# Software-pipelined ordering of the final graph-attention phase on ScalarE and VectorE

A Trainium2 kernel in raw Bass, reviewed for correctness before it was run.

## The reference

~~~python
import numpy as np
import jax
import jax.numpy as jnp
def _softmax(x, axis=-1):
    return jax.nn.softmax(x, axis=axis)
def _gelu(x):
    return jax.nn.gelu(x, approximate=True)
def _silu(x):
    return jax.nn.silu(x)
def _sigmoid(x):
    return jax.nn.sigmoid(x)
def _layernorm(x, axis=-1, eps=1e-05):
    m = jnp.mean(x, axis=axis, keepdims=True)
    v = jnp.var(x, axis=axis, keepdims=True)
    return (x - m) / jnp.sqrt(v + eps)
def _scatter_add(tgt, idx, src, axis=0):
    return tgt.at[idx].add(src)
def _segment_sum(src, seg, n):
    return jax.ops.segment_sum(src, seg, n)
kernel_name = 'mk_adj_preln_d2_adj_r2_8a39d0'
def setup_inputs(seed: int=0):
    np.random.seed(seed)
    _w = jnp.asarray
    def _rec_inputs():
        import jax
        import jax.numpy as jnp
        _gk = jax.random.key(seed)
        x = -0.0002928 + 1 * jax.random.normal(jax.random.fold_in(_gk, 1), (32, 256, 256), jnp.float32)
        _a = jax.random.bernoulli(jax.random.fold_in(_gk, 2), 0.0625, (32, 256, 256))
        _a = jnp.logical_or(_a, jnp.swapaxes(_a, -1, -2))
        _a = jnp.logical_or(_a, jnp.eye(256, dtype=bool))
        adj = _a.astype(jnp.int32)
        return (x, adj)
    x, adj = _rec_inputs()
    def _L0_gnn_setup():
        import jax, jax.numpy as jnp
        import numpy as np
        L = 3
        D = 256
        B, N = (8, 512)
        EPS = 1e-05
        def layernorm(x, gamma, beta):
            mu = jnp.mean(x, axis=-1, keepdims=True)
            var = jnp.var(x, axis=-1, keepdims=True)
            return (x - mu) * jax.lax.rsqrt(var + EPS) * gamma + beta
        key = jax.random.key(seed)
        ks = jax.random.split(key, 12)
        s = 1.0 / np.sqrt(D)
        node_features = jax.random.normal(ks[0], (B, N, D), dtype=jnp.float32)
        adjacency_matrix = jax.random.randint(ks[1], (B, N, N), 0, 2, dtype=jnp.int32)
        return {'node_features': node_features, 'adjacency_matrix': adjacency_matrix, 'attn_w': jax.random.normal(ks[2], (L, 2 * D), dtype=jnp.float32) * (1.0 / np.sqrt(2 * D)), 'attn_b': jax.random.normal(ks[3], (L,), dtype=jnp.float32) * 0.01, 'W1': jax.random.normal(ks[4], (L, D, 4 * D), dtype=jnp.float32) * s, 'b1': jnp.zeros((L, 4 * D), dtype=jnp.float32), 'W2': jax.random.normal(ks[5], (L, 4 * D, D), dtype=jnp.float32) * (1.0 / np.sqrt(4 * D)), 'b2': jnp.zeros((L, D), dtype=jnp.float32), 'g1': jnp.ones((L, D), dtype=jnp.float32), 'beta1': jnp.zeros((L, D), dtype=jnp.float32), 'g2': jnp.ones((L, D), dtype=jnp.float32), 'beta2': jnp.zeros((L, D), dtype=jnp.float32)}
    _L0_gnn_all = _L0_gnn_setup()
    _L0_gnn_in = {k: v for k, v in _L0_gnn_all.items() if k in ('attn_w', 'attn_b', 'W1', 'b1', 'W2', 'b2', 'g1', 'beta1', 'g2', 'beta2')}
    del _L0_gnn_all
    def _L1_gnn_setup():
        import jax, jax.numpy as jnp
        import numpy as np
        ALPHA = 0.2
        K_NUM = 16
        NEG_INF = -9000000000000000.0
        key = jax.random.key(seed)
        k1, k2, k3, k4 = jax.random.split(key, 4)
        B, N, F_in, F_out = (4, 1024, 256, 256)
        h = jax.random.normal(k1, (B, N, F_in), dtype=jnp.float32)
        adj = jax.random.randint(k2, (B, N, N), 0, 2, dtype=jnp.int32)
        def xavier(k, shape, gain=1.414):
            fan_in, fan_out = (shape[0], shape[1])
            bound = gain * np.sqrt(6.0 / (fan_in + fan_out))
            return jax.random.uniform(k, shape, jnp.float32, -bound, bound)
        W = xavier(k3, (F_in, F_out))
        a = xavier(k4, (2 * F_out, 1))
        return {'h': h, 'adj': adj, 'W': W, 'a': a}
    _L1_gnn_all = _L1_gnn_setup()
    _L1_gnn_in = {k: v for k, v in _L1_gnn_all.items() if k in ('W', 'a')}
    del _L1_gnn_all
    return {'x': x, 'adj': adj, 'L0_gnn_attn_w': _L0_gnn_in['attn_w'], 'L0_gnn_attn_b': _L0_gnn_in['attn_b'], 'L0_gnn_W1': _L0_gnn_in['W1'], 'L0_gnn_b1': _L0_gnn_in['b1'], 'L0_gnn_W2': _L0_gnn_in['W2'], 'L0_gnn_b2': _L0_gnn_in['b2'], 'L0_gnn_g1': _L0_gnn_in['g1'], 'L0_gnn_beta1': _L0_gnn_in['beta1'], 'L0_gnn_g2': _L0_gnn_in['g2'], 'L0_gnn_beta2': _L0_gnn_in['beta2'], 'L1_gnn_W': _L1_gnn_in['W'], 'L1_gnn_a': _L1_gnn_in['a']}
def reference(x, adj, L0_gnn_attn_w, L0_gnn_attn_b, L0_gnn_W1, L0_gnn_b1, L0_gnn_W2, L0_gnn_b2, L0_gnn_g1, L0_gnn_beta1, L0_gnn_g2, L0_gnn_beta2, L1_gnn_W, L1_gnn_a):
    import jax
    import jax.numpy as jnp
    def _L0_gnn_ref(node_features, adjacency_matrix, attn_w, attn_b, W1, b1, W2, b2, g1, beta1, g2, beta2):
        import jax, jax.numpy as jnp
        import numpy as np
        L = 3
        D = 256
        B, N = (8, 512)
        EPS = 1e-05
        def layernorm(x, gamma, beta):
            mu = jnp.mean(x, axis=-1, keepdims=True)
            var = jnp.var(x, axis=-1, keepdims=True)
            return (x - mu) * jax.lax.rsqrt(var + EPS) * gamma + beta
        n = adjacency_matrix.shape[-1]
        mask = adjacency_matrix.astype(jnp.float32) + jnp.eye(n, dtype=jnp.float32) > 0
        x = node_features
        d = x.shape[-1]
        for l in range(attn_w.shape[0]):
            si = x @ attn_w[l, :d]
            sj = x @ attn_w[l, d:]
            scores = si[:, :, None] + sj[:, None, :] + attn_b[l]
            scores = jnp.where(scores >= 0, scores, 0.2 * scores)
            scores = jnp.where(mask, scores, -jnp.inf)
            attn = jax.nn.softmax(scores, axis=-1)
            agg = jnp.einsum('bij,bjd->bid', attn, x)
            h = layernorm(x + agg, g1[l], beta1[l])
            ff = jax.nn.gelu(h @ W1[l] + b1[l], approximate=False) @ W2[l] + b2[l]
            x = layernorm(h + ff, g2[l], beta2[l])
        return x
    def _L1_gnn_ref(h, adj, W, a):
        import jax, jax.numpy as jnp
        import numpy as np
        ALPHA = 0.2
        K_NUM = 16
        NEG_INF = -9000000000000000.0
        F_out = W.shape[1]
        Wh = jnp.einsum('bnf,fo->bno', h, W)
        a1, a2 = (a[:F_out, 0], a[F_out:, 0])
        e_src = Wh @ a1
        e_dst = Wh @ a2
        e = e_src[:, :, None] + e_dst[:, None, :]
        e = jnp.where(e > 0, e, ALPHA * e)
        e = jnp.where(adj > 0, e, NEG_INF)
        attention = jax.nn.softmax(e, axis=2)
        topk_vals = jax.lax.top_k(attention, K_NUM)[0]
        kth = topk_vals[:, :, -1:]
        attention = jnp.where(attention < kth, 0.0, attention)
        h_prime = jnp.einsum('bij,bjo->bio', attention, Wh)
        return jax.nn.elu(h_prime)
    h = jnp.maximum(_layernorm(x, axis=-1), 0.0)
    x = x + _L0_gnn_ref(h, adj, L0_gnn_attn_w, L0_gnn_attn_b, L0_gnn_W1, L0_gnn_b1, L0_gnn_W2, L0_gnn_b2, L0_gnn_g1, L0_gnn_beta1, L0_gnn_g2, L0_gnn_beta2)
    h = jnp.maximum(_layernorm(x, axis=-1), 0.0)
    x = x + _L1_gnn_ref(h, adj, L1_gnn_W, L1_gnn_a)
    return x
_drawn_inputs = setup_inputs
def setup_inputs(seed=0):
    import zlib
    import numpy as np
    out = dict(_drawn_inputs(seed))
    spreads = {'L0_gnn_b1': (0.0, 0.1),
     'L0_gnn_b2': (0.0, 0.1),
     'L0_gnn_g1': (1.0, 0.2),
     'L0_gnn_beta1': (0.0, 0.1),
     'L0_gnn_g2': (1.0, 0.2),
     'L0_gnn_beta2': (0.0, 0.1)}
    factors = {'L0_gnn_attn_b': 180.025}
    for name, (base, spread) in spreads.items():
        noise = np.random.default_rng([zlib.crc32(name.encode()), seed]).standard_normal(out[name].shape)
        drawn = base * np.exp(spread * noise) if base else spread * noise
        out[name] = jnp.asarray(drawn.astype(out[name].dtype))
    for name, factor in factors.items():
        out[name] = (out[name] * factor).astype(out[name].dtype)
    return out
~~~

## The kernel before

This version passed the check below.

Parts that the change does not touch are left out, as marked.

~~~python
import concourse.bass as bass
from concourse import mybir
from contextlib import ExitStack
def gnn_adjacency_kernel(nc, x, adj, vectors, attn_b, w1, b1, w2, w_out, a_out, neg_mask, out):
    F32 = mybir.dt.float32
    F32R = mybir.dt.float32r
    BF16 = mybir.dt.bfloat16
    I32 = mybir.dt.int32
    ALU = mybir.AluOpType
    ACT = mybir.ActivationFunctionType
    AX = mybir.AxisListType
    P = 128
    BATCH, N, D = x.shape
    LAYERS, HIDDEN = w1.shape[0], w1.shape[2]
    GRAPHS = 2
    GROUPS = BATCH // GRAPHS
    NB = N // P
    KB = D // P
    TILES = GRAPHS * NB
    FB = HIDDEN // P
    TOK = TILES * P
    UNITS = LAYERS * GROUPS
    EPS = 1e-5
    SLOPE = 0.2
    TOP = 16
    DMA = 16
    VEC = ("w_src", "w_dst", "gamma1", "beta1", "b2", "gamma2", "beta2")
    NV = len(VEC)
# ... lines 29 to 34 left out
    with ctx:
        def sb(name, shape, dt):
            return ctx.enter_context(nc.sbuf_tensor(name, shape, dt))
        def sem(name):
            return ctx.enter_context(nc.semaphore(name))
# ... lines 40 to 79 left out
        mask_dram = nc.dram_tensor("mask_store", [GROUPS, P, TILES * N], BF16, kind="Internal").ap()
        z_ps = ctx.enter_context(nc.psum_tensor("z_ps", [P, 2, TOK], F32))
        y_ps = ctx.enter_context(nc.psum_tensor("y_ps", [P, TILES, D], F32))
        s_ps = ctx.enter_context(nc.psum_tensor("s_ps", [P, TILES, D], F32))
        t_ps = ctx.enter_context(nc.psum_tensor("t_ps", [P, 2, TOK], F32))
# ... lines 85 to 173 left out
        CHUNKS = 4
        NORMS_IN = GROUPS
        def norm1_index(u):
            return NORMS_IN + (0 if isinstance(u, int) and u == 0 else 2 * u - 1)
        def norm2_index(t):
            last = isinstance(t, int) and t == UNITS - 1
            return NORMS_IN + 2 * t + (1 if last else 2)
        def norm3_index(d):
# ... lines 182 to 188 left out
        def _(sp):
# ... lines 190 to 215 left out
            def load_mask(u):
                slot = u % 2
                g = u % GROUPS
                if not (isinstance(u, int) and u == 0):
                    wait_alone(sp, mask_loaded, DMA * u)
                if not (isinstance(u, int) and u < 2):
                    wait_alone(sp, scores_done, u - 1)
                sp.dma_start(mask[:, bass.ds(slot, 1), :, :].rearrange("p s c n -> p (s c n)"),
                             mask_dram[bass.ds(g, 1), :, :].rearrange("g p n -> (g p) n")
                             ).then_inc(mask_loaded, DMA)
            def load_weights(l, k):
# ... lines 227 to 229 left out
                else:
# ... lines 231 to 233 left out
                    dst = w_raw[:, k % 2, :].rearrange("p (f d) -> p f d", f=4)
                if not (isinstance(l, int) and l == 0 and k < 2):
                    wait_alone(sp, w_split, CHUNKS * l + k - 1)
                sp.dma_start(dst, src).then_inc(w_loaded[k % 2], DMA)
# ... lines 238 to 258 left out
            def load_again(d, slot):
                if isinstance(d, int) and d < 2:
                    wait_alone(sp, w_split, CHUNKS * LAYERS)
                    wait_alone(sp, res2_done, 2 * UNITS)
# ... lines 263 to 288 left out
        def _(pool):
# ... lines 290 to 302 left out
            def attend(u):
                wait_alone(pool, x_ready, u + 1)
                if not (isinstance(u, int) and u == 0):
                    wait_alone(pool, agg_done, u)
                nc.gpsimd.tensor_copy(x_hi[:, :, :], unit_state(u)).then_inc(x_hi_done, 1)
# ... lines 308 to 328 left out
            def step(l, t, l_next=None, l_after=None):
                if l_next is not None:
                    gather_scale(l_next, t + 1)
                if l_after is not None:
                    attend(t + 2)
                if l_next is not None:
                    gather_bias(l_next, t + 1)
                feed_scale(l, t)
            with pool.Fori(0, GROUPS) as g:
                root(g)
            attend(0)
            gather_scale(0, 0)
            gather_bias(0, 0)
            attend(1)
            with pool.Fori(0, LAYERS - 1) as l:
                with pool.Fori(0, GROUPS) as g:
                    t = l * GROUPS + g
                    step(l, t, (t + 1) // GROUPS, (t + 2) // GROUPS)
            last, t0 = LAYERS - 1, (LAYERS - 1) * GROUPS
            with pool.Fori(0, GROUPS - 2) as g:
                step(last, t0 + g, last, last)
            step(last, UNITS - 2, last)
            step(last, UNITS - 1)
            def add_input(d, slot, k):
                wait_alone(pool, xin_loaded[slot], DMA * (k + 1))
                nc.gpsimd.tensor_tensor(unit_state(d), unit_state(d),
                                        w_raw[:, slot, :].rearrange("p (c d) -> p c d", c=TILES),
                                        ALU.add).then_inc(x1_done, 1)
            def final_mask(d, slot, k):
                wait_alone(pool, adj2_loaded[slot], DMA * (k + 1))
                wait_alone(pool, scores_done, UNITS + d - 1)
                nc.gpsimd.tensor_scalar(mask[:, slot, :, :], h_bias[:, slot, :, :].bitcast(I32),
                                        0.0, 1.0, ALU.is_gt, ALU.subtract).then_inc(mask3_done, 1)
            def add_result(d, slot):
                wait_alone(pool, elu_done, d + 1)
                nc.gpsimd.tensor_tensor(unit_state(d), unit_state(d), elu[slot], ALU.add
                                        ).then_inc(out_ready, 1)
            def final_step(k, p):
                last = isinstance(k, int) and k == GROUPS - 1
                if not last:
                    root(norm3_index(k + 1))
                    final_mask(k + 1, 1 - p, (k + 1) // 2)
                if not (isinstance(k, int) and k == 0):
                    add_result(k - 1, 1 - p)
                if not (isinstance(k, int) and k + 2 >= GROUPS):
                    add_input(k + 2, p, (k + 2) // 2)
            add_input(0, 0, 0)
            root(norm3_index(0))
            final_mask(0, 0, 0)
            add_input(1, 1, 0)
            final_step(0, 0)
            with pool.Fori(0, GROUPS // 2 - 2) as i:
                final_step(2 * i + 1, 1)
                final_step(2 * i + 2, 0)
            final_step(GROUPS - 3, 1)
            final_step(GROUPS - 2, 0)
            final_step(GROUPS - 1, 1)
            add_result(GROUPS - 1, 1)
        @block.scalar
        def _(act):
            def unit_state(u):
                return state[:, bass.ds(u % GROUPS, 1), :, :].rearrange("p g c d -> p (g c d)")
            with act.Fori(0, GROUPS) as g:
                act.wait_ge(in_normed, g + 1)
                nc.scalar.activation(unit_state(g), unit_state(g), ACT.Relu).then_inc(x_ready, 1)
            def edge_scores(u):
                act.wait_ge(scores_done, u + 1)
                act.wait_ge(src_done, u + 1)
                if not (isinstance(u, int) and u == 0):
                    act.wait_ge(pt_done, u)
                for c in range(TILES):
                    ins = nc.scalar.activation(prob[:, c, :], s_ps[:, c, :], ACT.Identity,
                                               bias=src_b[:, c:c + 1])
                ins.then_inc(edges_done, 1)
            def exps(u):
                act.wait_ge(max_done, u + 1)
                for c in range(TILES):
                    ins = nc.scalar.activation(prob[:, c, :], prob[:, c, :], ACT.Exp,
                                               bias=neg_max[:, c:c + 1],
                                               accum_out=row_sum[:, c:c + 1])
                ins.then_inc(exp_done, 1)
            def transposed_hi(u):
                if not (isinstance(u, int) and u == 0):
                    act.wait_ge(agg_done, u)
                act.wait_ge(pt_done, u + 1)
                for b in range(GRAPHS):
                    nc.scalar.activation(pt_hi[:, b, :, :].rearrange("p j i -> p (j i)"),
                                         t_ps[:, b, :], ACT.Copy).then_inc(pt_hi_done, 1)
            def h_hi(v, func=ACT.Copy, base=0):
                if not base:
                    if not (isinstance(v, int) and v == 0):
                        act.wait_ge(z_done, FB * v)
                act.wait_ge(ht_done, v + base + 1)
                for k in range(KB):
                    nc.scalar.activation(ht_hi[:, k, :], t_ps[:, k, :], func).then_inc(ht_hi_done, 1)
            def gelu(l, t, f):
                act.wait_ge(z_done, FB * t + f + 1)
                if f >= 2:
                    act.wait_ge(g_split, FB * t + f - 1)
                nc.scalar.activation(g_raw[:, f % 2, :], z_ps[:, f % 2, :], ACT.Gelu,
                                     bias=b1_col[:, bass.ds(l * FB + f, 1)]).then_inc(g_done, 1)
                act.wait_ge(g_done, FB * t + f + 1)
                nc.scalar.activation(gt_hi[:, f, :], g_raw[:, f % 2, :], ACT.Copy
                                     ).then_inc(g_hi_done, 1)
            def split_weights(l):
                for k in range(CHUNKS):
                    act.wait_ge(w_loaded[k % 2], DMA * (2 * l + k // 2 + 1))
                    nc.scalar.activation(weight_chunk(True, k), w_raw[:, k % 2, :], ACT.Copy
                                         ).then_inc(w_hi_done, 1)
            def step(l, t, gathers=True, attends=True):
                for f in range(FB):
                    if f == 2 and gathers:
                        transposed_hi(t + 1)
                    gelu(l, t, f)
                if attends:
                    edge_scores(t + 2)
                    exps(t + 2)
                if gathers:
                    h_hi(t + 1)
            edge_scores(0)
            exps(0)
            transposed_hi(0)
            h_hi(0)
            edge_scores(1)
            exps(1)
            with act.Fori(0, LAYERS - 1) as l:
                split_weights(l)
                with act.Fori(0, GROUPS) as g:
                    step(l, l * GROUPS + g)
            last, t0 = LAYERS - 1, (LAYERS - 1) * GROUPS
            split_weights(last)
            with act.Fori(0, GROUPS - 2) as g:
                step(last, t0 + g)
            step(last, UNITS - 2, attends=False)
            step(last, UNITS - 1, gathers=False, attends=False)
            act.wait_ge(wo_loaded, 2 * DMA)
            nc.scalar.activation(wo_hi[:, 0:KB * D], g_raw[:, 0, :], ACT.Copy
                                 ).then_inc(wo_hi_done, 1)
            def project_hi(d, p):
                for b in range(2):
                    act.wait_ge(wh_done, 2 * d + b + 1)
                    nc.scalar.activation(wh_hi[p][:, 2 * b:2 * b + 2, :],
                                         y_ps[:, 2 * b:2 * b + 2, :], ACT.Copy
                                         ).then_inc(wh_hi_done, 1)
            def elu_parts(d, p):
                act.wait_ge(agg_done, UNITS + d + 1)
                act.wait_ge(neg_inv_done, d + 1)
                if not (isinstance(d, int) and d < 2):
                    act.wait_ge(out_ready, d - 1)
                for c in range(TILES):
                    nc.scalar.activation(elu[p][:, c, :], agg_ps[:, c, :], ACT.Relu,
                                         scale=neg_inv[:, c:c + 1]).then_inc(neg_part, 1)
                for c in range(TILES):
                    ins = nc.scalar.activation(agg_ps[:, c, :], agg_ps[:, c, :], ACT.Relu,
                                               scale=row_inv[:, c:c + 1])
                ins.then_inc(pos_part, 1)
                act.wait_ge(neg_part, TILES * (d + 1))
                nc.scalar.activation(elu[p], elu[p], ACT.Exp, scale=-1.0).then_inc(elu_exp, 1)
            def final_step(k, p):
                exps(UNITS + k)
                if not (isinstance(k, int) and k == GROUPS - 1):
                    h_hi(k + 1, ACT.Relu, UNITS)
                    project_hi(k + 1, 1 - p)
                transposed_hi(UNITS + k)
                if not (isinstance(k, int) and k == GROUPS - 1):
                    edge_scores(UNITS + k + 1)
                elu_parts(k, p)
            h_hi(0, ACT.Relu, UNITS)
            project_hi(0, 0)
            edge_scores(UNITS)
            final_steps(act, final_step)
        @block.tensor
        def _(pe):
            def split_product(out_ap, pairs, first=True, last=True):
                for n, (l_hi, l_lo, r_hi, r_lo) in enumerate(pairs):
                    nc.tensor.matmul(out_ap, l_hi, r_hi, start=(first and n == 0), stop=False)
                    nc.tensor.matmul(out_ap, l_hi, r_lo, start=False, stop=False)
                    ins = nc.tensor.matmul(out_ap, l_lo, r_hi, start=False,
                                           stop=(last and n == len(pairs) - 1))
                return ins
            def scores(u, slot=None):
                if slot is None:
                    pe.wait_ge(mask_loaded, DMA * (u + 1))
                    slot = u % 2
                pe.wait_ge(dst_done, u + 1)
                for c in range(TILES):
                    first = c // NB * NB
                    nc.tensor.matmul(s_ps[:, c, :], neg_diag[:, :],
                                     mask[:, bass.ds(slot, 1), c, :].rearrange("p s n -> p (s n)"),
                                     start=True, stop=False)
                    for j in range(NB):
                        cols = s_ps[:, c, j * P:(j + 1) * P]
                        for part in (dst_hi, dst_lo):
                            ins = nc.tensor.matmul(
                                cols, part[:, first + j:first + j + 1].to_broadcast([P, P]),
                                ident_r[:, :], start=False,
                                stop=(part is dst_lo and j == NB - 1))
                ins.then_inc(scores_done, 1)
            def transpose_prob(u, ready):
                pe.wait_ge(ready[0], ready[1])
                for b in range(GRAPHS):
                    for j in range(NB):
                        for i in range(NB):
                            at = j * N + i * P
                            ins = nc.tensor.transpose(t_ps[:, b, at:at + P],
                                                      prob[:, b * NB + i, j * P:(j + 1) * P],
                                                      ident[:, :])
                ins.then_inc(pt_done, 1)
            def aggregate(u, to=s_ps, feat_hi=x_hi, feat_lo=x_lo):
                pe.wait_ge(pt_split, GRAPHS * (u + 1))
                pe.wait_ge(x_split, u + 1)
                for b in range(GRAPHS):
                    for i in range(NB):
                        at = slice(i * P, (i + 1) * P)
                        ins = split_product(to[:, b * NB + i, :],
                                            [(pt_hi[:, b, j, at], pt_lo[:, b, j, at],
                                              feat_hi[:, b * NB + j, :], feat_lo[:, b * NB + j, :])
                                             for j in range(NB)])
                ins.then_inc(agg_done, 1)
            def transpose_h(ready):
                pe.wait_ge(ready[0], ready[1])
                for k in range(KB):
                    for c in range(TILES):
                        ins = nc.tensor.transpose(t_ps[:, k, c * P:(c + 1) * P],
                                                  h[:, c, k * P:(k + 1) * P], ident[:, :])
                ins.then_inc(ht_done, 1)
            def expand(t, f):
                if f == 0:
                    pe.wait_ge(ht_split, KB * (t + 1))
                if f >= 2:
                    pe.wait_ge(g_done, FB * t + f - 1)
                at = slice(f * P, (f + 1) * P)
                split_product(z_ps[:, f % 2, :],
                              [(w1_hi[:, k, at], w1_lo[:, k, at], ht_hi[:, k, :], ht_lo[:, k, :])
                               for k in range(KB)]).then_inc(z_done, 1)
            def contract(t, c):
                at = slice(c * P, (c + 1) * P)
                for f in range(FB):
                    if c == 0:
                        pe.wait_ge(g_split, FB * t + f + 1)
                    pairs = [(gt_hi[:, f, at], gt_lo[:, f, at], w2_hi[:, f, :], w2_lo[:, f, :])]
                    ins = split_product(y_ps[:, c, :], pairs, f == 0, f == FB - 1)
                if c % 2:
                    ins.then_inc(y_done, 1)
            def step(t, gathers=True, attends=True):
                for f in range(FB):
                    if f == 2 and gathers:
                        transpose_prob(t + 1, (exp_done, t + 2))
                    if f == 4 and gathers:
                        aggregate(t + 1)
                    expand(t, f)
                if attends:
                    pe.wait_ge(res1_done, t + 2)
                    scores(t + 2)
                contract(t, 0)
                contract(t, 1)
                contract(t, 2)
                if gathers:
                    transpose_h((h_done, t + 2))
                contract(t, 3)
            pe.wait_ge(ident_set, 3)
            scores(0)
            transpose_prob(0, (exp_done, 1))
            aggregate(0)
            pe.wait_ge(pt_split, GRAPHS)
            transpose_h((h_done, 1))
            pe.wait_ge(res1_done, 1)
            scores(1)
            with pe.Fori(0, LAYERS - 1) as l:
                wait_alone(pe, w_split, CHUNKS * (l + 1))
                with pe.Fori(0, GROUPS) as g:
                    step(l * GROUPS + g)
            t0 = (LAYERS - 1) * GROUPS
            pe.wait_ge(w_split, CHUNKS * LAYERS)
            with pe.Fori(0, GROUPS - 2) as g:
                step(t0 + g)
            step(UNITS - 2, attends=False)
            step(UNITS - 1, gathers=False, attends=False)
            def project(d):
                pe.wait_ge(ht_split, KB * (UNITS + d + 1))
                if not (isinstance(d, int) and d == 0):
                    pe.wait_ge(dst_done, UNITS + d)
                    pe.wait_ge(x_split, UNITS + d)
                for c in range(TILES):
                    at = slice(c * P, (c + 1) * P)
                    ins = split_product(y_ps[:, c, :],
                                        [(ht_hi[:, k, at], ht_lo[:, k, at],
                                          wo_hi[:, k * D:(k + 1) * D],
                                          wo_lo[:, k * D:(k + 1) * D]) for k in range(KB)])
                    if c % 2:
                        ins.then_inc(wh_done, 1)
            def final_scores(d, p):
                pe.wait_ge(mask3_done, d + 1)
                scores(UNITS + d, p)
            def final_step(k, p):
                more = not (isinstance(k, int) and k == GROUPS - 1)
                if more:
                    pe.wait_ge(pt_split, GRAPHS * (UNITS + k))
                    transpose_h((norm3_done, k + 2))
                    project(k + 1)
                    pe.wait_ge(ht_split, KB * (UNITS + k + 2))
                transpose_prob(UNITS + k, (kept_done, k + 1))
                if more:
                    final_scores(k + 1, 1 - p)
                aggregate(UNITS + k, agg_ps, wh_hi[p], wh_lo[p])
            pe.wait_ge(wo_split, 1)
            transpose_h((norm3_done, 1))
            project(0)
            final_scores(0, 0)
            final_steps(pe, final_step)
        @block.vector
        def _(dve):
            def unit_state(u):
                return state[:, bass.ds(u % GROUPS, 1), :, :].rearrange("p g c d -> p (g c) d")
            def tile_state(u, c):
                return state[:, bass.ds(u % GROUPS, 1), c, :].rearrange("p g d -> p (g d)")
            def moments(n, rows):
                for c in range(TILES):
                    ins = nc.vector.bn_stats(stats[:, c, :], rows(c))
                ins.then_inc(stats_done, 1)
                wait_alone(dve, stats_done, n + 1)
                for c in range(TILES):
                    ins = nc.vector.bn_aggr(mean_var[:, c, :], stats[:, c, :])
                ins.then_inc(aggr_done, 1)
            def normalise(n, rows, to, done):
                dve.wait_ge(rstd_done, n + 1)
                for c in range(TILES):
# ... lines 656 to 705 left out
            def source_scores(l, u):
                dve.wait_ge(x_ready, u + 1)
                if not (isinstance(u, int) and u == 0):
                    dve.wait_ge(pt_done, u)
                node_products(lambda c: tile_state(u, c), 0, layer_row(l, "w_src"))
# ... lines 711 to 734 left out
            def residual1(u):
                dve.wait_ge(agg_done, u + 1)
                dve.wait_ge(inv_done, u + 1)
                if not (isinstance(u, int) and u == 0):
                    dve.wait_ge(h_bias_done, u)
                    dve.wait_ge(ht_done, u)
# ... lines 741 to 749 left out
                normalise(norm1_index(u), lambda c: h[:, c, :], lambda c: h[:, c, :], norm1_done)
            def h_low(v):
                for k in range(KB):
                    dve.wait_ge(ht_hi_done, KB * v + k + 1)
                    nc.vector.tensor_tensor(ht_lo[:, k, :], t_ps[:, k, :],
                                            ht_hi[:, k, :].bitcast(F32), ALU.subtract
                                            ).then_inc(ht_split, 1)
            def feed_low(t, f):
                dve.wait_ge(g_hi_done, FB * t + f + 1)
                nc.vector.tensor_tensor(gt_lo[:, f, :], g_raw[:, f % 2, :],
                                        gt_hi[:, f, :].bitcast(F32), ALU.subtract
                                        ).then_inc(g_split, 1)
            def residual2(t, b):
                dve.wait_ge(y_done, 2 * t + b + 1)
                dve.wait_ge(h_bias_done, t + 1)
                rows = state[:, bass.ds(t % GROUPS, 1), 2 * b:2 * b + 2, :].rearrange(
                    "p g c d -> p (g c) d")
                hb = h_bias[:, bass.ds(t % 2, 1), 2 * b:2 * b + 2, :].rearrange(
                    "p s c d -> p (s c) d")
                nc.vector.tensor_tensor(rows, y_ps[:, 2 * b:2 * b + 2, :], hb, ALU.add
                                        ).then_inc(res2_done, 1)
            def norm2_moments(t):
                wait_alone(dve, res2_done, 2 * (t + 1))
                moments(norm2_index(t), lambda c: tile_state(t, c))
            def norm2(t):
                normalise(norm2_index(t), lambda c: tile_state(t, c), lambda c: tile_state(t, c),
                          norm2_done)
            def split_weights(l):
                for k in range(CHUNKS):
                    dve.wait_ge(w_hi_done, CHUNKS * l + k + 1)
                    nc.vector.tensor_tensor(weight_chunk(False, k), w_raw[:, k % 2, :],
                                            weight_chunk(True, k).bitcast(F32), ALU.subtract
                                            ).then_inc(w_split, 1)
            def step(t, gathers=True, l_after=None):
                for f in range(FB):
                    if gathers:
                        if f == 2:
                            transposed_low(t + 1)
                            invert(t + 1)
                        if f == 5:
                            residual1(t + 1)
                        if f == 6:
                            norm1_moments(t + 1)
                    if l_after is not None:
                        if f == 3:
                            source_scores(l_after, t + 2)
                        if f == 4:
                            target_scores(l_after, t + 2)
                    feed_low(t, f)
                if gathers:
                    norm1(t + 1)
                if l_after is not None:
                    row_max(t + 2)
                residual2(t, 0)
                if gathers:
                    h_low(t + 1)
                residual2(t, 1)
                norm2_moments(t)
                if l_after is not None:
                    x_low(t + 2)
                norm2(t)
            def attend(u):
                source_scores(0, u)
                target_scores(0, u)
                row_max(u)
                x_low(u)
            attend(0)
            transposed_low(0)
            invert(0)
            residual1(0)
            norm1_moments(0)
            norm1(0)
            h_low(0)
            attend(1)
            with dve.Fori(0, LAYERS - 1) as l:
                split_weights(l)
                with dve.Fori(0, GROUPS) as g:
                    t = l * GROUPS + g
                    step(t, l_after=(t + 2) // GROUPS)
            last, t0 = LAYERS - 1, (LAYERS - 1) * GROUPS
            split_weights(last)
            with dve.Fori(0, GROUPS - 2) as g:
                step(t0 + g, l_after=last)
            step(UNITS - 2)
            step(UNITS - 1, gathers=False)
            dve.wait_ge(wo_hi_done, 1)
            nc.vector.tensor_tensor(wo_lo[:, 0:KB * D], g_raw[:, 0, :],
                                    wo_hi[:, 0:KB * D].bitcast(F32), ALU.subtract
                                    ).then_inc(wo_split, 1)
            def norm3_moments(d):
                wait_alone(dve, x1_done, d + 1)
                moments(norm3_index(d), lambda c: tile_state(d, c))
            def norm3(d):
                dve.wait_ge(ht_done, UNITS + d)
                normalise(norm3_index(d), lambda c: tile_state(d, c), lambda c: h[:, c, :],
                          norm3_done)
            def relu_low(d):
                for k in range(KB):
                    dve.wait_ge(ht_hi_done, KB * (UNITS + d) + k + 1)
                    nc.vector.scalar_tensor_tensor(ht_lo[:, k, :], t_ps[:, k, :], 0.0,
                                                   ht_hi[:, k, :].bitcast(F32), ALU.max,
                                                   ALU.subtract).then_inc(ht_split, 1)
            def project_low(d, p):
                for b in range(2):
                    dve.wait_ge(wh_hi_done, 2 * d + b + 1)
                    ins = nc.vector.tensor_tensor(
                        wh_lo[p][:, 2 * b:2 * b + 2, :], y_ps[:, 2 * b:2 * b + 2, :],
                        wh_hi[p][:, 2 * b:2 * b + 2, :].bitcast(F32), ALU.subtract)
                ins.then_inc(x_split, 1)
            def top_eight(d):
                for c in range(TILES):
                    ins = nc.vector.max(top8[:, c, :], prob[:, c, :])
                ins.then_inc(top8_done, 1)
                wait_alone(dve, top8_done, d + 1)
                for c in range(TILES):
                    ins = nc.vector.match_replace(rest[:, c, :], top8[:, c, :], prob[:, c, :], -1.0)
                ins.then_inc(replaced, 1)
            def keep_top(d):
                wait_alone(dve, replaced, d + 1)
                for c in range(TILES):
                    ins = nc.vector.max(next8[:, c, :], rest[:, c, :])
                ins.then_inc(next8_done, 1)
                dve.wait_ge(next8_done, d + 1)
                kth = TOP - 8 - 1
                for c in range(TILES):
                    ins = nc.vector.scalar_tensor_tensor(prob[:, c, :], prob[:, c, :],
                                                         next8[:, c, kth:kth + 1], prob[:, c, :],
                                                         ALU.is_ge, ALU.mult)
                ins.then_inc(kept_done, 1)
            def join_parts(d, p):
                dve.wait_ge(pos_part, d + 1)
                dve.wait_ge(elu_exp, d + 1)
                for b in range(2):
                    at = slice(2 * b, 2 * b + 2)
                    ins = nc.vector.scalar_tensor_tensor(elu[p][:, at, :], elu[p][:, at, :], -1.0,
                                                         agg_ps[:, at, :], ALU.add, ALU.add)
                ins.then_inc(elu_done, 1)
            def project_scores(d):
                dve.wait_ge(wh_done, 2 * d + 2)
                node_products(lambda c: y_ps[:, c, :], 0, vec[:, 0, 0, :], wh_unused)
                ins = node_products(lambda c: y_ps[:, c, :], 1, vec[:, 0, 1, :], wh_unused)
                node_scores_end(UNITS + d, ins, None)
            rest = g_raw[:, :, :].rearrange("p s (c n) -> p (s c) n", n=N)
            dve.wait_ge(wo_loaded, 2 * DMA)
            norm3_moments(0)
            norm3(0)
            relu_low(0)
            project_low(0, 0)
            project_scores(0)
            def final_step(k, p):
                u = UNITS + k
                more = not (isinstance(k, int) and k == GROUPS - 1)
                if more:
                    norm3_moments(k + 1)
                row_max(u)
                if not (isinstance(k, int) and k == 0):
                    join_parts(k - 1, 1 - p)
                if more:
                    norm3(k + 1)
                invert(u)
                dve.wait_ge(inv_done, u + 1)
                nc.vector.tensor_scalar(neg_inv[:, :], row_inv[:, :], -1.0, None, ALU.mult
                                        ).then_inc(neg_inv_done, 1)
                top_eight(k)
                if more:
                    relu_low(k + 1)
                keep_top(k)
                if more:
                    project_low(k + 1, 1 - p)
                    project_scores(k + 1)
                transposed_low(u)
            final_steps(dve, final_step)
            join_parts(GROUPS - 1, 1)
def kernel(**inputs):
    import numpy as np
    import concourse.bacc as bacc
    from concourse import mybir as mb
    from concourse.bass_utils import run_bass_kernel_spmd
    get = {k: np.ascontiguousarray(v) for k, v in inputs.items()}
    layers, d2 = get["L0_gnn_attn_w"].shape
    d = d2 // 2
    w = get["L0_gnn_attn_w"]
    vectors = np.stack([w[:, :d], w[:, d:], get["L0_gnn_g1"], get["L0_gnn_beta1"], get["L0_gnn_b2"],
                        get["L0_gnn_g2"], get["L0_gnn_beta2"]], axis=1).reshape(-1)
    b1 = get["L0_gnn_b1"]
    b1_cols = b1.reshape(layers, -1, 128).transpose(2, 0, 1).reshape(128, -1)
    eye = np.eye(128, dtype=np.float32)
    arrays = {
        "x": get["x"], "adj": get["adj"], "vectors": vectors, "attn_b": get["L0_gnn_attn_b"],
        "w1": get["L0_gnn_W1"], "b1": b1_cols, "w2": get["L0_gnn_W2"], "w_out": get["L1_gnn_W"],
        "a_out": get["L1_gnn_a"].reshape(-1),
        "diagonals": np.concatenate([eye, eye * np.float32(9e15)], axis=1),
    }
    nc = bacc.Bacc("TRN2", target_bir_lowering=False, num_devices=1)
    arrays = {f"in_{k}": np.ascontiguousarray(v) for k, v in arrays.items()}
    args = [nc.dram_tensor(k, a.shape, mb.dt.from_np(a.dtype), kind="ExternalInput").ap()
            for k, a in arrays.items()]
    out = nc.dram_tensor("out_x", get["x"].shape, mb.dt.float32, kind="ExternalOutput").ap()
    gnn_adjacency_kernel(nc, *args, out)
    r = run_bass_kernel_spmd(nc, [arrays], core_ids=[0])
    return r.results[0]["out_x"]
~~~

## The change

The last phase runs one attention layer with top-16 selection over 16 groups, and each compute engine has its own `final_step`. The change delays ScalarE's ELU work by one step, so `elu_parts(k - 1, 1 - p)` runs inside step k after `h_hi(k + 1, ...)`, and the last group's ELU runs after the loop. On VectorE, `norm3`, `top_eight` and `relu_low` move ahead of `join_parts` and `invert`. The next group's normalisation and transpose, and the first half of the top-k search, can then proceed without waiting for the previous group's ELU.

~~~diff
--- before.py
+++ after.py
@@ -484,20 +484,24 @@
                 ins.then_inc(pos_part, 1)
                 act.wait_ge(neg_part, TILES * (d + 1))
                 nc.scalar.activation(elu[p], elu[p], ACT.Exp, scale=-1.0).then_inc(elu_exp, 1)
             def final_step(k, p):
+                more = not (isinstance(k, int) and k == GROUPS - 1)
                 exps(UNITS + k)
-                if not (isinstance(k, int) and k == GROUPS - 1):
+                if more:
                     h_hi(k + 1, ACT.Relu, UNITS)
+                if not (isinstance(k, int) and k == 0):
+                    elu_parts(k - 1, 1 - p)
+                if more:
                     project_hi(k + 1, 1 - p)
                 transposed_hi(UNITS + k)
-                if not (isinstance(k, int) and k == GROUPS - 1):
+                if more:
                     edge_scores(UNITS + k + 1)
-                elu_parts(k, p)
             h_hi(0, ACT.Relu, UNITS)
             project_hi(0, 0)
             edge_scores(UNITS)
             final_steps(act, final_step)
+            elu_parts(GROUPS - 1, 1)
         @block.tensor
         def _(pe):
             def split_product(out_ap, pairs, first=True, last=True):
                 for n, (l_hi, l_lo, r_hi, r_lo) in enumerate(pairs):
@@ -901,19 +905,19 @@
                 more = not (isinstance(k, int) and k == GROUPS - 1)
                 if more:
                     norm3_moments(k + 1)
                 row_max(u)
+                if more:
+                    norm3(k + 1)
+                top_eight(k)
+                if more:
+                    relu_low(k + 1)
                 if not (isinstance(k, int) and k == 0):
                     join_parts(k - 1, 1 - p)
-                if more:
-                    norm3(k + 1)
                 invert(u)
                 dve.wait_ge(inv_done, u + 1)
                 nc.vector.tensor_scalar(neg_inv[:, :], row_inv[:, :], -1.0, None, ALU.mult
                                         ).then_inc(neg_inv_done, 1)
-                top_eight(k)
-                if more:
-                    relu_low(k + 1)
                 keep_top(k)
                 if more:
                     project_low(k + 1, 1 - p)
                     project_scores(k + 1)
~~~

## The check

The check is the build for the chip, then a run in the instruction-level simulator with its race detector on. The run must end, and the outputs must be finite and agree with the reference within bounds. The ways it can end:

A. it passes
B. a data race: two accesses to the same memory (SBUF, PSUM or DRAM) that nothing orders, a PSUM bank conflict among them
C. a semaphore race: a wait that different increments can meet, or an increment or clear that is not ordered with a wait and can change what the wait sees
D. deadlock or hang: instructions wait on each other for ever, whether the build finds the cycle, the simulator stops, or the run times out
E. NaN or inf turns up in an output or on the way
F. wrong values: finite, but they differ from the reference by more than the check allows
G. a read of memory that was never written or still holds another tile's data, or an access out of bounds
H. the build refuses the kernel: no space, an operand or instruction that the hardware rules do not allow, or a check of the builder such as low-precision accumulation
I. the chip stops the program with an error

## The review, before the run

Sizes: BATCH 32 gives GROUPS = 16, TILES = 4, UNITS = 48, KB = 2.

**`prob`, ScalarE writes against VectorE reads.** `exps(UNITS + k)` rewrites `prob[:, c, :]` in place, after `act.wait_ge(max_done, u + 1)`, and signals `exp_done`. `top_eight(k)` reads the same `prob[:, c, :]`, first in `nc.vector.max` and then in `match_replace`. It contains no wait on ScalarE; its only wait is `top8_done`, which VectorE itself increments.

In the old order `invert(u)` stood before `top_eight(k)`. Its body is not shown, but it consumes `row_sum`, which `exps` accumulates. In the old final phase no other call between `row_max(u)` and `top_eight(k)` could follow `exps(u)`, so `invert` must carry the `exp_done` wait. The change puts `top_eight(k)` ahead of `invert(u)`.

The remaining paths by which `exps(48 + k)` could reach VectorE before `top_eight(k)` are these:
- `row_max(u)` produces `max_done`, which `exps` waits for, so it is upstream.
- `norm3(k + 1)` waits for `ht_done` at 48 + k + 1. PE reaches that count with the `transpose_h` of group k, in step k-1 or in the prologue for k = 0.
- `rstd_done` for group k+1 follows Pool's `root` and VectorE's own moments. It has no link to `exps`.
- `relu_low(k + 1)` waits for `ht_hi_done`, which ScalarE increments after `exps(48 + k)` in program order. That would order the two, but the call stands after `top_eight(k)`.
- `join_parts` and `invert` now come later still.

No edge remains. At k = 0 VectorE need not have seen `exp_done` reach 49 when it scans `prob`. At k = 15 `more` is false, so `top_eight` directly follows `row_max`, and `max_done` releases ScalarE at the same moment.

The Trainium skill's "ScalarE: Activation LUTs" gives about 280 ns + 0.833 ns per element for an ACTIVATE with a pointer bias. That is about 0.49 µs per 256-wide tile and about 2 µs for four. At k = 15 VectorE begins reading tile 0 at once, so there the accesses really overlap. Besides the race, the eight maxima could be taken from unexponentiated scores.

**Second doubt, `out_ready`.** `elu_parts` skips its wait only for `isinstance(d, int) and d < 2`. With the call now at `k - 1`, the first looped step (k = 1) passes a non-integer d equal to 0 and emits `act.wait_ge(out_ready, d - 1)`, a wait for -1. Formerly the smallest looped value was d = 1, a wait for 0. A signed compare passes; an unsigned one would hang. It is reached on ScalarE in step 1, after step 0's unordered `prob` accesses.

**`row_inv`, `neg_inv`.** `elu_parts(k - 1)` now reads them during step k. `join_parts(k - 1)` waits for `pos_part` and `elu_exp` and precedes `invert(u)`, so they are not overwritten early. Safe.

**`row_sum`.** `exps(48 + k + 1)` waits for `max_done` from the next `row_max`. That follows `dve.wait_ge(inv_done, u + 1)`, so the earlier inversion has finished. Safe.

**`agg_ps`.** The next `aggregate` waits for `pt_split` from `transposed_low(u)`, which VectorE issues after `join_parts(k - 1)`. Both ELU passes are finished by then. Safe.

**`elu` buffers.** Slot `1 - p` matches d = k-1 on ScalarE and VectorE. The epilogue uses slot 1 for group 15. Apart from the -1 threshold, the wait for `add_result(d - 2)` is right.

**Counts.** `elu_parts` runs for d = 0 to 15 once each, in order. `neg_part` reaches 4(d + 1), and `pos_part` and `elu_exp` reach d + 1, matching the waits.

**Cycles.** `relu_low(k + 1)` needs `h_hi(k + 1)`, which precedes `elu_parts(k - 1)` on ScalarE. `h_hi` needs PE's `transpose_h`, which needs `norm3(k + 1)`, already issued. Apart from the -1 wait, there is no deadlock.

**Shapes, dtypes and operand rules** are unchanged.

The place that deserves the least trust is `top_eight(k)` ahead of `invert(u)`.

Chances: A 3%, B 86%, C 1%, D 5%, E 1%, F 2%, G 0.5%, H 1%, I 0.5%.

Forecast: B

## The result

The version failed with a data race.

~~~text
RaceCondition: Single-core race (core 0)
WRITE(prob) without proper synchronization with prior op READ(prob) which is DVE instruction #3033, but this WRITE is only synchronized with DVE instructions through #3028.
Prior Instruction I-3776 : DVE Max out=[dt.float32@top8_set:[[32, 128], [1, 8]]] in=[dt.float32@prob_set:[[1024, 128], [1, 256]]] 
Current Instruction I-1254 : ACT Activation wait:S[max_done]>=49 out=[dt.float32@prob_set:[[1024, 128], [1, 256]], dt.float32@row_sum_set:[[4, 128], [1, 1]]] in=[dt.float32@prob_set:[[1024, 128], [1, 256]], dt.float32@neg_max_set:[[4, 128], [1, 1]], 1, 0] func=ActivationFunctionType.Exp 
~~~

## The repair

A later version passed the same check. Against the failing version:

~~~diff
--- before.py
+++ after.py
@@ -467,20 +467,18 @@
             def project_hi(d, p):
                 for b in range(2):
                     act.wait_ge(wh_done, 2 * d + b + 1)
                     nc.scalar.activation(wh_hi[p][:, 2 * b:2 * b + 2, :],
                                          y_ps[:, 2 * b:2 * b + 2, :], ACT.Copy
                                          ).then_inc(wh_hi_done, 1)
             def elu_parts(d, p):
                 act.wait_ge(agg_done, UNITS + d + 1)
                 act.wait_ge(neg_inv_done, d + 1)
-                if not (isinstance(d, int) and d < 2):
-                    act.wait_ge(out_ready, d - 1)
                 for c in range(TILES):
                     nc.scalar.activation(elu[p][:, c, :], agg_ps[:, c, :], ACT.Relu,
                                          scale=neg_inv[:, c:c + 1]).then_inc(neg_part, 1)
                 for c in range(TILES):
                     ins = nc.scalar.activation(agg_ps[:, c, :], agg_ps[:, c, :], ACT.Relu,
                                                scale=row_inv[:, c:c + 1])
                 ins.then_inc(pos_part, 1)
                 act.wait_ge(neg_part, TILES * (d + 1))
                 nc.scalar.activation(elu[p], elu[p], ACT.Exp, scale=-1.0).then_inc(elu_exp, 1)
@@ -494,18 +492,19 @@
                 if more:
                     project_hi(k + 1, 1 - p)
                 transposed_hi(UNITS + k)
                 if more:
                     edge_scores(UNITS + k + 1)
             h_hi(0, ACT.Relu, UNITS)
             project_hi(0, 0)
             edge_scores(UNITS)
             final_steps(act, final_step)
+            act.wait_ge(out_ready, GROUPS - 2)
             elu_parts(GROUPS - 1, 1)
         @block.tensor
         def _(pe):
             def split_product(out_ap, pairs, first=True, last=True):
                 for n, (l_hi, l_lo, r_hi, r_lo) in enumerate(pairs):
                     nc.tensor.matmul(out_ap, l_hi, r_hi, start=(first and n == 0), stop=False)
                     nc.tensor.matmul(out_ap, l_hi, r_lo, start=False, stop=False)
                     ins = nc.tensor.matmul(out_ap, l_lo, r_hi, start=False,
                                            stop=(last and n == len(pairs) - 1))
@@ -855,18 +854,19 @@
                                                    ALU.subtract).then_inc(ht_split, 1)
             def project_low(d, p):
                 for b in range(2):
                     dve.wait_ge(wh_hi_done, 2 * d + b + 1)
                     ins = nc.vector.tensor_tensor(
                         wh_lo[p][:, 2 * b:2 * b + 2, :], y_ps[:, 2 * b:2 * b + 2, :],
                         wh_hi[p][:, 2 * b:2 * b + 2, :].bitcast(F32), ALU.subtract)
                 ins.then_inc(x_split, 1)
             def top_eight(d):
+                wait_alone(dve, exp_done, UNITS + d + 1)
                 for c in range(TILES):
                     ins = nc.vector.max(top8[:, c, :], prob[:, c, :])
                 ins.then_inc(top8_done, 1)
                 wait_alone(dve, top8_done, d + 1)
                 for c in range(TILES):
                     ins = nc.vector.match_replace(rest[:, c, :], top8[:, c, :], prob[:, c, :], -1.0)
                 ins.then_inc(replaced, 1)
             def keep_top(d):
                 wait_alone(dve, replaced, d + 1)
~~~

## Which parts matter

Each of these was run through the same check:

- only the part of the repair at lines 476 to 477 (from `if not (isinstance(d, int) and d < 2):`) of the failing version: failed with a data race, as before
- only the part of the repair at lines 503 to 503 (from `elu_parts(GROUPS - 1, 1)`) of the failing version: failed with a data race, as before
- the repair without its part at lines 503 to 503 (from `elu_parts(GROUPS - 1, 1)`) of the failing version: failed with a data race ("RaceCondition: Single-core race (core 0) / WRITE(vec) without proper synchronization with prior op READ(vec) which is Pool instruction #611, but this WRITE is only synchronized with Pool instructions through #610. / Prior Instruction I-829 :  PL TensorTensor out=[dt.float32@state_set+13312:[[16384, 128], [1, 1024]]] in=[dt.float32@state_set+13312:[[16384, 128], [1, 1024]], dt.float32@vec_set+3584:[[5376, 128], [1, 1024]]] op=AluOpType.add  update:S[out_ready]++1")
- the repair without its part at lines 864 to 864 (from `for c in range(TILES):`) of the failing version: failed with a data race, as before

## Why

The fault is the new place of `top_eight(k)` in VectorE's `final_step`. After the change the order is `row_max(u)`, `norm3(k + 1)`, `top_eight(k)`, `relu_low(k + 1)`, `join_parts`, `invert(u)`. `top_eight` reads `prob[:, c, :]` with `nc.vector.max` and `match_replace`, and its only wait is on VectorE's own `top8_done`.

ScalarE rewrites the same `prob[:, c, :]` in `exps(u)`. That function waits only for `act.wait_ge(max_done, u + 1)` and signals `exp_done`. Once `row_max(u)` has raised `max_done`, nothing orders the Exp instructions against `top_eight(k)`.

In the old order `invert(u)` stood before `top_eight(k)`. Its body is left out, but the wait on `exp_done` must come from it. The other calls in between wait on nothing that follows `exps(u)`, and that version passed.

The message fits. The Exp has `wait:S[max_done]>=49`, so u = 48 and k = 0. Neither `prob_set` nor `top8_set` carries an offset, so both instructions are on c = 0. The Exp is synchronised with VectorE through #3028, and the Max is #3033, so the `max_done` signal does not cover it. The checker met the read first and reports a write after an unordered read. The order the algorithm needs is the reverse: Exp first, then Max.

The line that removes the fault is `wait_alone(dve, exp_done, UNITS + d + 1)` at the head of `top_eight`. By d = 0, `exps` has run for u = 0 to 47, so 49 means the last Exp of u = 48 has finished. This is a cure: the top-8 search now always sees exponentiated scores. The repair without this line fails as before. Each of the other two parts alone also fails as before.

The other two parts do not touch the race on `prob`; they belong together. The repair takes the `out_ready` wait out of `elu_parts` and puts `act.wait_ge(out_ready, GROUPS - 2)` before `elu_parts(GROUPS - 1, 1)`.

Without the second part, a Pool add and a write to `vec` race. The Pool instruction has `state_set+13312`, and 13312 / 1024 = 13, so it is `add_result` for group 13, reading `elu[1]`. The write's instruction is not printed. It fits the last `elu_parts`, for group 15, which also writes slot 1. `add_result(13)` brings `out_ready` to 14, which is GROUPS - 2. The failing version already had that wait for d = 15, so this line only restores what the first part removes.

Inside the steps the removed wait appears to be covered. `h_hi(k + 1)` follows Pool's `root(norm3_index(k + 1))` through `transpose_h` and `norm3`. In Pool's order that `root` comes after `add_result(k - 3)`, the last reader of the slot that `elu_parts(k - 1, 1 - p)` overwrites. For the last step the same link through `h_hi(15)` in step 14 covers `add_result(12)`. This rests on the visible code and on the passing run; the body of `root` is left out.

The `exp_done` line alone was not run, so whether it would pass by itself is not known. Whether the looped `act.wait_ge(out_ready, d - 1)`, which would ask for -1 at d = 0, would then have done harm is also not settled.

## On a chip

It could also do harm on a chip: VectorE could pick its maxima from scores that are not yet exponentiated, or from a mixture, and `keep_top` could then apply a wrong threshold. This rests on the code and on the Trainium skill's "Trainium Architecture — The Big Picture", which says engines run in parallel and are ordered only by semaphores. No chip run is shown.

## The review in hindsight

The review was right about the cause, the buffer, the engines and the step. The deciding move was to notice that `top_eight` contains "no wait on ScalarE" and then to list every other path by which `exps(48 + k)` could reach VectorE. It rejected `row_max`, `norm3`, `relu_low`, `join_parts` and `invert` one by one. It also inferred the `exp_done` wait inside the unprinted `invert`, because `invert` consumes `row_sum` and no other call in between could follow `exps(u)`. Its statement that at k = 0 VectorE "need not have seen `exp_done` reach 49" matches the repair's wait value.

Its second doubt, the wait for -1 on `out_ready`, was rightly placed after the race in time. The evidence does not decide it. Its finding that "the wait for `add_result(d - 2)` is right" is borne out for the last group: the repair without the `out_ready` wait before the final `elu_parts` failed with a race on `vec`.

## What to carry to other kernels

When a call is moved earlier on one engine, list the waits inside every call it jumps over, and ask which later calls were relying on them. A function that reads another engine's output should carry its own wait on that output, as the repaired `top_eight` does. When a wait is removed as redundant, check the epilogue separately: here the final `elu_parts` still needed its `out_ready` wait, and the run without it raced.
